# A change to a kernel

A Trainium2 kernel in raw Bass. Each change is traced through the code before it is run; then its result is given, and at the end why.

## The inputs

The reference program's inputs, by name, type and shape:

~~~text
L0_attn_x: float32 [8, 512, 128]
L0_attn_W_qkv: float32 [384, 128]
L0_attn_W_out: float32 [128, 128]
L0_ffn_W_r: float32 [128, 128]
L0_ffn_W_k: float32 [128, 128]
L0_ffn_W_v: float32 [128, 128]
L0_ffn_mu_r: float32 [128]
L0_ffn_mu_k: float32 [128]
~~~

## The kernel

This version passes the check below. Parts that the changes do not touch are left out, as marked.

~~~python
import concourse.bass as bass
from concourse import mybir
from contextlib import ExitStack
B, T, D = 8, 512, 128
H, HD = 16, 8
G = 4
NG = H // G
NB = T // 128
NN = B * NG
PARTS = 3
KR = PARTS * PARTS * HD
KM = KR + PARTS
VW = 32
# ... lines 14 to 27 stand in the diff
        def sb(name, shape, dt=f32):
            return ctx.enter_context(nc.sbuf_tensor(name, shape, dt))
        def sem(name):
            return ctx.enter_context(nc.semaphore(name))
        ident = sb("ident", [128, 128])
        ident_b = sb("ident_b", [128, 128], bf16)
        mask = sb("mask", [128, 128])
# ... lines 35 to 41 stand in the diff
        wo_t = sb("wo_t", [128, 128])
        ffn_t = sb("ffn_t", [128, 3, 128])
        mu = sb("mu", [128, 2])
        mu_rest = sb("mu_rest", [128, 2])
        z_all = sb("z_all", [128, B * NB, 128])
        v_all = sb("v_all", [128, B * NB, 128])
        stats = sb("stats", [128, B * NB, 6])
        mean = sb("mean", [128, B * NB])
        rstd = sb("rstd", [128, B * NB])
# ... lines 51 to 61 stand in the diff
        ka = sb("ka", [KM, NG, G * T], bf16)
        vs = sb("vs", [128, NG, NB, G, VW])
        probs = sb("probs", [128, 2, 10, 512])
        nmax = sb("nmax", [128, 2, G * NB])
        nmax_rest = sb("nmax_rest", [128, G * NB])
        nsplit = sb("nsplit", [128, 2, 128], bf16)
        nmax_t = sb("nmax_t", [PARTS * G * NB, 2, 128], bf16)
        o_raw = sb("o_raw", [128, T])
        den_inv = sb("den_inv", [128, NB, G])
        o_tok = sb("o_tok", [128, NB, H, HD])
        o_t = sb("o_t", [128, T])
        x1 = sb("x1", [128, 2, NB, 128])
# ... lines 74 to 103 stand in the diff
        mid_done = [sem(f"mid_done_{u}") for u in "qk"]
        lo_done = [sem(f"lo_done_{u}") for u in "qk"]
        parked = [[sem(f"parked_{u}{s}") for s in range(2)] for u in "qk"]
        qk_ld = [sem(f"qk_ld{c}") for c in range(NG)]
        max_ld = [sem(f"max_ld{c}") for c in range(NG)]
# ... lines 109 to 122 stand in the diff
                    step(b, c)
            with eng.Fori(1, B - 1) as b:
                for c in range(NG):
                    step(b, c)
            for c in range(NG):
                step(B - 1, c)
        def ahead(b, c, lead):
            bb, cc = b + (c + lead) // NG, (c + lead) % NG
            n = NG * bb + cc
            if isinstance(n, int) and not 0 <= n < NN:
                return None
            return n, bb, cc
# ... lines 135 to 166 stand in the diff
                    n, bb, cc = g
                    if not isinstance(b, int) or b >= 0:
                        sp.wait_ge(S["p2_ready"], 10 * (n - 3))
                    def rows(parts, lo, hi):
                        return parts[bb, cc, lo:hi].rearrange("a (d g) t -> (a d) (g t)", g=G)
                    for r in range(PARTS):
                        at = 24 * r
                        sp.dma_start(ka[at:at + 24, cc, :], rows(k_parts, 0, 3)).then_inc(qk_ld[cc], 16)
                        n1 = 3 - r
                        sp.dma_start(qa[at:at + 8 * n1, cc, :], rows(q_parts, r, 3)).then_inc(qk_ld[cc], 16)
                        if r:
                            sp.dma_start(qa[at + 8 * n1:at + 24, cc, :], rows(q_parts, 0, r)).then_inc(qk_ld[cc], 16)
                g = ahead(b, c, 2)
                if g:
                    n, bb, cc = g
                    sp.wait_ge(S["mt_ready"], n + 1)
                    for p in range(PARTS):
                        sp.dma_start(qa[KR + p:KR + p + 1, cc, :].rearrange("o (x q) -> o x q", q=128),
                                     nmax_t[16 * p:16 * p + 16, cc % 2, :]).then_inc(max_ld[cc], 16)
# ... lines 186 to 226 stand in the diff
                    pe.wait_ge(qk_ld[cc], 16 * 8 * (bb + 1))
                if not (isinstance(n, int) and n == 0 and t < 2):
                    pe.wait_ge(S["p1_reduced"], 6 * n + t - 1)
                i, g0, heads, per = P1[t]
                keys = 128 * (i + 1)
                for h in range(heads):
                    at = 512 * (h // per) + keys * (h % per)
# ... lines 234 to 267 left out
            def av(g, j):
                n, bb, cc = g
# ... lines 270 to 272 left out
                    pe.wait_ge(S["o_ready"], n)
                for h in range(G):
                    mm = pe.matmul(ps_o[32 * h:32 * h + 32, 128 * j:T], vs[:, cc, j, h, :],
# ... lines 276 to 287 stand in the diff
                pe.transpose(ps_m[:, 0:64].bitcast(bf16), nsplit[:, cc % 2, :], ident_b[:, :]).then_inc(S["mt_ps"], 1)
            def o_transposes(g):
                n, bb, cc = g
                pe.wait_ge(S["o_ready"], n + 1)
                for j in range(NB):
                    mm = pe.transpose(ps_m[:, 128 * j:128 * j + 128], o_raw[:, 128 * j:128 * j + 128], ident[:, :])
                mm.then_inc(S["ot_raw_ps"], 1)
            def step(b, c):
                new, scored, mult, maxed, post = (ahead(b, c, k) for k in (4, 2, 1, 3, 0))
# ... lines 297 to 302 left out
                def pv(j):
                    if mult:
# ... lines 305 to 320 stand in the diff
                p1(2)
                p2(4)
# ... lines 323 to 330 stand in the diff
                    mm.then_inc(S["otok_ps"], 1)
                p1(4)
# ... lines 333 to 337 left out
                if post and c == NG - 1:
                    pe.wait_ge(S["ot_ready"], post[1] + 1)
                    for j in range(NB):
                        mm = pe.matmul(ps_m[:, 128 * j:128 * j + 128], o_t[:, 128 * j:128 * j + 128],
                                       wo_t[:, :], start=True, stop=True)
                    mm.then_inc(S["y_ps"], 1)
# ... lines 344 to 417 stand in the diff
                    if not scored:
                        return
                    n, bb, cc = scored
                    for t in range(t0, t1):
                        if t == 0 and not (isinstance(n, int) and n < 2):
                            act.wait_ge(S["av_done"], n - 1)
                        act.wait_ge(S["p2_ready"], 10 * n + t + 1)
                        act.activation(probs[:, cc % 2, t, :], bank[t % 2][:, :], ACT.Exp,
                                       scale=SCALE).then_inc(S["exp_done"], 1)
                exps(0, 7)
                if post and c == NG - 1:
                    act.wait_ge(S["otok_ps"], post[1] + 1)
                    act.wait_ge(S["y_ps"], post[1])
                    copy(o_t[:, :], ps_m[:, :]).then_inc(S["ot_ready"], 1)
                exps(7, 9)
                if mult:
# ... lines 434 to 436 left out
                    copy(o_raw[:, :], ps_o[:, :]).then_inc(S["o_ready"], 1)
                exps(9, 10)
            groups(act, step)
            def root(k):
# ... lines 441 to 488 stand in the diff
                    if not new:
                        return
                    n, bb, cc = new
                    if t == 0 and not (isinstance(n, int) and n < 2):
                        dve.wait_ge(S["ns_ready"], n - 1)
                    dve.wait_ge(S["p1_ready"], 6 * n + t + 1)
                    i, g0, heads, per = P1[t]
                    keys = 128 * (i + 1)
                    src = wide[t % 2][:, 0:512 * (heads // per)].rearrange("p (k n) -> p k n", n=512)[:, :, 0:keys * per]
                    dst = nmax[:, cc % 2, :].rearrange("p (g i) -> p g i", i=NB)[:, g0:g0 + heads, i]
                    if per > 1:
# ... lines 500 to 512 stand in the diff
                    o = ps_m[:, :].rearrange("p (j g w) -> p j g w", j=NB, g=G)
                    dve.wait_ge(S["ot_raw_ps"], n + 1)
                    dve.wait_ge(S["o_normed"], n)
                    dve.wait_ge(S["otok_ps"], bb)
                    dve.reciprocal(den_inv[:, :, :], o[:, :, :, HD]).then_inc(S["den_ready"], 1)
# ... lines 518 to 525 stand in the diff
                        dve.wait_ge(S["z_in"], 16)
                    dve.wait_ge(S["y_ps"], bb + 1)
                    z = z_all[:, bass.ds(bb * NB, NB), :]
                    dve.tensor_tensor(z, ps_m[:, :].rearrange("p (i d) -> p i d", i=NB), z, ALU.add).then_inc(S["z_ready"], 1)
                    dve.wait_ge(S["z_ready"], bb + 1)
                    for j in range(NB):
                        dve.bn_stats(stats[:, bass.ds(bb * NB + j, 1), :].rearrange("p a k -> p (a k)"),
                                     z_all[:, bass.ds(bb * NB + j, 1), :].rearrange("p a d -> p (a d)")).then_inc(S["z_stats"], 1)
            groups(dve, step)
            chain = [0]
            def link(ins):
                chain[0] += 1
                ins.then_inc(S["norm_chain"], 1)
                dve.wait_ge(S["norm_chain"], chain[0])
            def norms(k):
# ... lines 541 to 547 left out
                dve.tensor_tensor(var[:, :], var[:, :], half[:, :], ALU.add).then_inc(S["var_ready"], 1)
                dve.wait_ge(S["std_ready"], k)
                dve.reciprocal(rstd[:, :], std[:, :]).then_inc(S["norm_ready"], 1)
                dve.wait_ge(S["norm_ready"], k)
            dve.wait_ge(S["z_stats"], B * NB)
            norms(1)
            def normalise(n, j, dst):
# ... lines 555 to 594 stand in the diff
        def _(pool):
# ... lines 596 to 613 stand in the diff
                    n, bb, cc = new
                    if not (isinstance(n, int) and n < 4):
                        wait(S["av_done"], n - 3)
                    src = v_all[:, bass.ds(bb * NB, NB), 32 * cc:32 * cc + 32].rearrange("p j (g d) -> p j g d", g=G)
                    pool.tensor_copy(vs[:, cc, :, :, 0:HD], src).then_inc(S["v_slot"], 1)
                if maxed:
                    n, bb, cc = maxed
                    nm, rest_, parts = nmax[:, cc % 2, :], nmax_rest[:, :], nsplit[:, cc % 2, :]
                    wait(S["p1_reduced"], 6 * n + 6)
# ... lines 623 to 631 left out
                if scored:
                    n, bb, cc = scored
# ... lines 634 to 637 left out
                    wait(S["exp_done"], 10 * n + 8)
                    keep_causal(probs[:, cc % 2, 0:8, 0:128])
                    keep_causal(probs[:, cc % 2, 4:8, 384:512])
# ... lines 641 to 658 stand in the diff
    angles = np.outer(np.arange(T, dtype=np.float32), freqs.astype(np.float32)).astype(np.float32)
    d_of_row = np.arange(128) // G % HD
    cos = np.cos(angles).T[d_of_row // 2]
    sin = np.sin(angles).T[d_of_row // 2] * np.where(d_of_row % 2, 1.0, -1.0)[:, None]
    eye = np.eye(128)
    causal = np.triu(np.full((128, 128), NEG), 1)
    return {n: np.ascontiguousarray(a, dtype=np.float32)
            for n, a in (("rope_cos", cos), ("rope_sin", sin), ("eye", eye), ("causal", causal))}
def kernel(L0_attn_x, L0_attn_W_qkv, L0_attn_W_out, L0_ffn_W_r, L0_ffn_W_k, L0_ffn_W_v, L0_ffn_mu_r, L0_ffn_mu_k):
    import numpy as _np
    import concourse.bacc as _bacc
    from concourse import mybir as _mybir
# ... lines 671 to 678 stand in the diff
        args.append(nc.dram_tensor(f"in_{name}", a.shape, _mybir.dt.from_np(a.dtype), kind="ExternalInput").ap())
    for name in ("q_parts", "k_parts"):
        args.append(nc.dram_tensor(name, (B, NG, PARTS, 32, T), _mybir.dt.bfloat16, kind="Internal").ap())
    args.append(nc.dram_tensor("out_0", (B, T, D), _mybir.dt.float32, kind="ExternalOutput").ap())
# ... lines 683 to 685 left out
~~~

## The check

Each version is built for the chip and then run in the instruction-level simulator with its race detector on. The run must end, and the outputs must be finite and agree with the reference within bounds. A version can fail by a data race, a semaphore race, a deadlock, NaN or inf, wrong values, a read of memory that it has not written, or a refusal by the build. The simulator fills memory that was never written with NaN and refuses most reads of bytes that still belong to an earlier tile.

## Change 1, to the kernel above

~~~diff
--- before.py
+++ after.py
@@ -14,14 +14,14 @@
 EPS = 1e-5
 NEG = -3.0e38
 SCALE = float(HD) ** -0.5
-def attention_block(nc, x, w_qkv, w_out, w_r, w_k, w_v, mu_r, mu_k, rope_cos, rope_sin, eye, causal,
+TWO_ONES = 1.0019378662109375
+def attention_block(nc, x, x_t, w_q, w_k, w_v, w_out, w_ffn, mu_r, mu_k, rope_cos, rope_sin, eye, causal,
                     q_parts, k_parts, out):
     f32 = mybir.dt.float32
     bf16 = mybir.dt.bfloat16
     ALU = mybir.AluOpType
     ACT = mybir.ActivationFunctionType
     AX = mybir.AxisListType
-    x_rows = x.rearrange("b (i p) d -> b p i d", p=128)
     out_rows = out.rearrange("b (i p) d -> b p i d", p=128)
     ctx = ExitStack()
     with ctx:
@@ -35,7 +35,6 @@
         mask_b = sb("mask_b", [128, 128], bf16)
         cos = sb("cos", [128, T])
         sin = sb("sin", [128, T])
-        w_rows = sb("w_rows", [128, 7, 128])
         wq_t = sb("wq_t", [128, 2, 128])
         wk_t = sb("wk_t", [128, 2, 128])
         wv_t = sb("wv_t", [128, 128])
@@ -51,11 +50,11 @@
         half = sb("half", [128, B * NB])
         var = sb("var", [128, B * NB])
         std = sb("std", [128, B * NB])
-        x_in = sb("x_in", [128, 2, NB, 128])
+        shift = sb("shift", [128, B * NB])
         xt = sb("xt", [128, 2, T])
         rot_a = sb("rot_a", [128, 2, T])
         rot_b = sb("rot_b", [128, 2, T])
-        rot = sb("rot", [128, 2, T])
+        rot = sb("rot", [128, 2, 2, T])
         rest = sb("rest", [128, 2, T])
         split = sb("split", [128, 2, 2, PARTS, T], bf16)
         qa = sb("qa", [KM, NG, G * T], bf16)
@@ -74,30 +73,28 @@
         x1_t = sb("x1_t", [128, 2, T + 1])
         scaled = sb("scaled", [128, 2, T])
         mixed = sb("mixed", [128, 2, 2, T])
-        k_relu = sb("k_relu", [128, T])
+        k_relu = sb("k_relu", [128, 2, T])
         k_sq = sb("k_sq", [128, 2, T])
-        gate_e = sb("gate_e", [128, T])
-        gate_d = sb("gate_d", [128, T])
-        gate = sb("gate", [128, T])
+        gate = sb("gate", [128, 2, T])
         gated = sb("gated", [128, T])
         bank = [ctx.enter_context(nc.psum_tensor(f"bank{i}", [128, 512], f32)) for i in range(2)]
         wide = [ctx.enter_context(nc.psum_tensor(f"wide{i}", [128, 1024], f32)) for i in range(2)]
         ps_o = ctx.enter_context(nc.psum_tensor("ps_o", [128, 512], f32))
         ps_m = ctx.enter_context(nc.psum_tensor("ps_m", [128, 512], f32))
-        ps_x = ps_m
         ps_qk = [wide[0][:, 0:512], wide[0][:, 512:1024], wide[1][:, 0:512], wide[1][:, 512:1024]]
-        ps_v = ps_o
+        ps_v = [ps_o, ps_m]
+        ps_x1t, ps_fv = bank, [ps_o, ps_m]
+        ps_k, ps_r = [wide[s][:, 0:512] for s in range(2)], [wide[s][:, 512:1024] for s in range(2)]
         S = {n: sem(n) for n in (
-            "weights_in consts_in z_in mu_in fills ident_cast w_ps w_ready mu_ready "
-            "xt_ps xt_ready proj_done q_mul qs_mul k_mul ks_mul q_ps qs_ps k_ps ks_ps "
-            "v_ps v_ready "
+            "weights_in late_weights_in consts_in rope_in z_in mu_in fills ka_ones ident_cast mu_ready "
+            "q_mul qs_mul k_mul ks_mul q_ps qs_ps k_ps ks_ps v_ps v_ready "
             "p1_ready p1_reduced ns_chain ns_ready mt_ps mt_ready "
             "p2_ready exp_done v_slot mask_done av_done o_ready ot_raw_ps den_ready o_normed "
             "otok_ps ot_ready y_ps z_ready z_stats "
-            "norm_chain var_ready std_ready norm_ready x1_ready x1_ps x1t_ready scaled_r scaled_k "
-            "mix_r mix_k kps rps relu_done sq_done exp_gate gate_one gate_inv vps2 gated_done z2_ready "
-            "z2_stats out_ready stored").split()}
-        x_in_ld = [sem(f"x_in_ld{s}") for s in range(2)]
+            "norm_chain var_ready std_ready norm_ready x1_ready x1_ps x1t_ready scaled "
+            "mix_r mix_k fk_ps r_ps relu_done sq_done gate_ready fv_ps gated_done z2_ready "
+            "z2_stats shift_ready out_ready out_ready_act stored").split()}
+        xt_ld = [sem(f"xt_ld{s}") for s in range(2)]
         rot_done = [sem(f"rot_done_{u}") for u in "qk"]
         hi_done = [sem(f"hi_done_{u}") for u in "qk"]
         rest_done = [sem(f"rest_done_{u}") for u in "qk"]
@@ -109,14 +106,22 @@
         block = ctx.enter_context(nc.Block())
         mul_of = [S["q_mul"], S["qs_mul"], S["k_mul"], S["ks_mul"]]
         ps_of = [S["q_ps"], S["qs_ps"], S["k_ps"], S["ks_ps"]]
-        def pairs(eng, turn):
-            for s in range(2):
-                turn(s, 0, s, True)
+        def turns(eng, turn, lead):
+            for m in range(-lead, 2):
+                turn(m, m // 2, m % 2)
             with eng.Fori(1, B // 2 - 1) as i:
                 for s in range(2):
-                    turn(2 * i + s, i, s, True)
-            for s in range(2):
-                turn(B - 2 + s, B // 2 - 1, s, s == 0)
+                    turn(2 * i + s, i, s)
+            for m in range(B - 2, B):
+                turn(m, m // 2, m % 2)
+        def batch(m, i, s, lead):
+            n = m + lead
+            if isinstance(n, int) and not 0 <= n < B:
+                return None
+            return n, i + (s + lead) // 2, (s + lead) % 2
+        def after(eng, semaphore, value):
+            if not (isinstance(value, int) and value <= 0):
+                eng.wait_ge(semaphore, value)
         def groups(eng, step):
             for b in (-1, 0):
                 for c in range(NG):
@@ -135,32 +140,38 @@
         P1 = [(3, 0, 2, 1), (3, 2, 2, 1), (2, 0, 2, 1), (2, 2, 2, 1), (1, 0, 4, 2), (0, 0, 4, 4)]
         @block.sync
         def _(sp):
-            sp.dma_start(w_rows[:, 0:3, :], w_qkv.rearrange("(a p) c -> p a c", p=128)).then_inc(S["weights_in"], 16)
+            sp.dma_start(wq_t[:, :, :], w_q).then_inc(S["weights_in"], 16)
+            sp.dma_start(xt[:, 0, :], x_t[:, 0:T]).then_inc(xt_ld[0], 16)
+            sp.dma_start(wk_t[:, :, :], w_k).then_inc(S["weights_in"], 16)
+            sp.dma_start(wv_t[:, :], w_v).then_inc(S["weights_in"], 16)
+            sp.dma_start(cos[:, :], rope_cos).then_inc(S["rope_in"], 16)
+            sp.dma_start(sin[:, :], rope_sin).then_inc(S["rope_in"], 16)
+            sp.dma_start(xt[:, 1, :], x_t[:, T:2 * T]).then_inc(xt_ld[1], 16)
             sp.dma_start(ident[:, :], eye).then_inc(S["consts_in"], 16)
-            for s in range(2):
-                sp.dma_start(x_in[:, s], x_rows[s]).then_inc(x_in_ld[s], 16)
-            for a, w in ((3, w_out), (4, w_r), (5, w_k), (6, w_v)):
-                sp.dma_start(w_rows[:, a, :], w).then_inc(S["weights_in"], 16)
             sp.dma_start(mask[:, :], causal).then_inc(S["consts_in"], 16)
-            sp.dma_start(cos[:, :], rope_cos).then_inc(S["consts_in"], 16)
-            sp.dma_start(sin[:, :], rope_sin).then_inc(S["consts_in"], 16)
+            sp.dma_start(wo_t[:, :], w_out).then_inc(S["late_weights_in"], 16)
+            sp.dma_start(ffn_t[:, :, :], w_ffn).then_inc(S["late_weights_in"], 16)
             sp.dma_start(mu[:, 0:1], mu_r.rearrange("(p a) -> p a", a=1)).then_inc(S["mu_in"], 16)
             sp.dma_start(mu[:, 1:2], mu_k.rearrange("(p a) -> p a", a=1)).then_inc(S["mu_in"], 16)
             sp.dma_start(z_all[:, :, :], x.rearrange("b (i p) d -> p (b i) d", p=128)).then_inc(S["z_in"], 16)
-            def park(n, i, s, more):
-                if more and not (isinstance(n, int) and n >= B - 2):
-                    sp.wait_ge(S["xt_ps"], n + 1)
-                    sp.dma_start(x_in[:, s], x_rows[n + 2]).then_inc(x_in_ld[s], 16)
-                for u, parts in enumerate((q_parts, k_parts)):
-                    sp.wait_ge(lo_done[u], n + 1)
-                    for c in range(NG):
-                        sp.dma_start(parts[n, c].rearrange("a p t -> p a t"),
-                                     split[32 * c:32 * c + 32, u, s]).then_inc(parked[u][s], 16)
-            pairs(sp, park)
+            def park(m, i, s):
+                new, done = batch(m, i, s, 2), batch(m, i, s, 0)
+                if done and new:
+                    n, ii, ss = new
+                    sp.wait_ge(S["v_ps"], n - 1)
+                    sp.dma_start(xt[:, ss, :], x_t[:, bass.ds(n * T, T)]).then_inc(xt_ld[ss], 16)
+                if done:
+                    n, ii, ss = done
+                    for u, parts in enumerate((q_parts, k_parts)):
+                        sp.wait_ge(lo_done[u], n + 1)
+                        for c in range(NG):
+                            sp.dma_start(parts[n, c].rearrange("a p t -> p a t"),
+                                         split[32 * c:32 * c + 32, u, ss]).then_inc(parked[u][ss], 16)
+            turns(sp, park, 1)
             for u in range(2):
                 for s in range(2):
                     sp.wait_ge(parked[u][s], 16 * NG * (B // 2))
-            sp.wait_ge(S["fills"], 4)
+            sp.wait_ge(S["ka_ones"], 1)
             def feed(b, c):
                 g = ahead(b, c, 4)
                 if g:
@@ -186,41 +197,32 @@
             groups(sp, feed)
             with sp.Fori(0, B) as b:
                 sp.wait_ge(S["out_ready"], b + 1)
+                sp.wait_ge(S["out_ready_act"], b + 1)
                 sp.dma_start(out_rows[b], z_all[:, bass.ds(b * NB, NB), :]).then_inc(S["stored"], 16)
             sp.wait_ge(S["stored"], 16 * B)
         @block.tensor
         def _(pe):
-            pe.wait_ge(S["weights_in"], 16 * 5)
-            pe.wait_ge(S["consts_in"], 16 * 4)
-            for a in range(7):
-                mm = pe.transpose((bank[0] if a < 4 else bank[1])[:, 128 * (a % 4):128 * (a % 4) + 128],
-                                  w_rows[:, a, :], ident[:, :])
-            mm.then_inc(S["w_ps"], 1)
-            def x_transposes(n, i, s):
-                pe.wait_ge(x_in_ld[s], 16 * (i + 1))
-                pe.wait_ge(S["xt_ready"], n)
+            pe.wait_ge(S["weights_in"], 16 * 3)
+            def project(m, i, s):
+                new = batch(m, i, s, 1)
+                if not new:
+                    return
+                n, ii, ss = new
+                pe.wait_ge(xt_ld[ss], 16 * (ii + 1))
+                for a, w in enumerate((wq_t[:, 0, :], wq_t[:, 1, :], wk_t[:, 0, :], wk_t[:, 1, :])):
+                    after(pe, mul_of[a], n)
+                    pe.matmul(ps_qk[a], w, xt[:, ss, :], start=True, stop=True).then_inc(ps_of[a], 1)
+                after(pe, S["v_ready"], n - 1)
                 for j in range(NB):
-                    mm = pe.transpose(ps_x[:, 128 * j:128 * j + 128], x_in[:, s, j, :], ident[:, :])
-                mm.then_inc(S["xt_ps"], 1)
-            def project(n, i, s, more):
-                pe.wait_ge(S["xt_ready"], n + 1)
-                for a, w in enumerate((wq_t[:, 0, :], wq_t[:, 1, :], wk_t[:, 0, :], wk_t[:, 1, :])):
-                    pe.wait_ge(mul_of[a], n)
-                    pe.matmul(ps_qk[a], w, xt[:, s, :], start=True, stop=True).then_inc(ps_of[a], 1)
-                    if a == 1 and more:
-                        x_transposes(n + 1, i + s, 1 - s)
-                pe.wait_ge(S["v_ready"], n)
-                for j in range(NB):
-                    mm = pe.matmul(ps_v[:, 128 * j:128 * j + 128], xt[:, s, 128 * j:128 * j + 128],
+                    mm = pe.matmul(ps_v[ss][:, 128 * j:128 * j + 128], xt[:, ss, 128 * j:128 * j + 128],
                                    wv_t[:, :], start=True, stop=True)
                 mm.then_inc(S["v_ps"], 1)
-            x_transposes(0, 0, 0)
-            pe.wait_ge(S["w_ready"], 9)
-            pairs(pe, project)
+            turns(pe, project, 1)
             for m in mul_of:
                 pe.wait_ge(m, B)
             pe.wait_ge(S["v_ready"], B)
             pe.wait_ge(S["ident_cast"], 2)
+            pe.wait_ge(S["late_weights_in"], 32)
             def p1_tile(g, t):
                 n, bb, cc = g
                 if t == 0:
@@ -276,12 +278,6 @@
                                    p_block(cc % 2, h, j), start=(j == 0), stop=(j == NB - 1))
                 if j == NB - 1:
                     mm.then_inc(S["av_done"], 1)
-            def small_bank_free(b, c):
-                g = ahead(b, c, 0)
-                if g:
-                    pe.wait_ge(S["o_normed"], g[0])
-                    if c == 0:
-                        pe.wait_ge(S["z_ready"], g[1])
             def max_transpose(g):
                 n, bb, cc = g
                 pe.wait_ge(S["ns_ready"], n + 1)
@@ -305,16 +301,16 @@
                         av(mult, j)
                 p2(0)
                 p1(0)
-                small_bank_free(b, c)
-                if maxed:
-                    max_transpose(maxed)
                 p2(1)
                 pv(0)
                 p1(1)
                 p2(2)
-                if maxed:
-                    pe.wait_ge(S["mt_ready"], maxed[0] + 1)
                 if post:
+                    after(pe, S["o_normed"], post[0])
+                    last = post[0] + 3
+                    pe.wait_ge(S["mt_ready"], min(last, NN) if isinstance(last, int) else last)
+                    if c == 0:
+                        after(pe, S["z_ready"], post[1])
                     o_transposes(post)
                 p2(3)
                 pv(1)
@@ -323,8 +319,15 @@
                 p1(3)
                 p2(5)
                 pv(2)
+                if post:
+                    pe.wait_ge(S["o_normed"], post[0] + 1)
+                if maxed:
+                    if not post:
+                        after(pe, S["mt_ready"], maxed[0])
+                    max_transpose(maxed)
                 if post and c == NG - 1:
-                    pe.wait_ge(S["o_normed"], post[0] + 1)
+                    if maxed:
+                        pe.wait_ge(S["mt_ready"], maxed[0] + 1)
                     for j in range(NB):
                         mm = pe.transpose(ps_m[:, 128 * j:128 * j + 128],
                                           o_tok[:, j].rearrange("p h d -> p (h d)"), ident[:, :])
@@ -344,74 +347,56 @@
                 p2(9)
             groups(pe, step)
             pe.wait_ge(S["z_ready"], B)
-            def channel_mix(n, i, s, more):
-                xk = wide[s][:, 0:512]
-                rv = wide[s][:, 512:1024]
-                pe.wait_ge(S["x1_ready"], n + 1)
-                pe.wait_ge(S["relu_done"], n)
-                for j in range(NB):
-                    mm = pe.transpose(xk[:, 128 * j:128 * j + 128], x1[:, s, j, :], ident[:, :])
-                mm.then_inc(S["x1_ps"], 1)
-                pe.wait_ge(S["mix_r"], n + 1)
-                pe.wait_ge(S["gated_done"], n)
-                for j in range(NB):
-                    mm = pe.matmul(rv[:, 128 * j:128 * j + 128], mixed[:, s, 0, 128 * j:128 * j + 128],
-                                   ffn_t[:, 0, :], start=True, stop=True)
-                mm.then_inc(S["rps"], 1)
-                pe.wait_ge(S["mix_k"], n + 1)
-                pe.matmul(xk, ffn_t[:, 1, :], mixed[:, s, 1, :], start=True, stop=True).then_inc(S["kps"], 1)
-                pe.wait_ge(S["sq_done"], n + 1)
-                pe.wait_ge(S["exp_gate"], n + 1)
-                for j in range(NB):
-                    mm = pe.matmul(rv[:, 128 * j:128 * j + 128], k_sq[:, s, 128 * j:128 * j + 128],
-                                   ffn_t[:, 2, :], start=True, stop=True)
-                mm.then_inc(S["vps2"], 1)
-            pairs(pe, channel_mix)
+            def channel_mix(m, i, s):
+                new, mid, old = (batch(m, i, s, k) for k in (2, 1, 0))
+                if new:
+                    n, _, ss = new
+                    pe.wait_ge(S["x1_ready"], n + 1)
+                    after(pe, S["x1t_ready"], n - 1)
+                    for j in range(NB):
+                        mm = pe.transpose(ps_x1t[ss][:, 128 * j:128 * j + 128], x1[:, ss, j, :], ident[:, :])
+                    mm.then_inc(S["x1_ps"], 1)
+                if mid:
+                    n, _, ss = mid
+                    pe.wait_ge(S["mix_r"], n + 1)
+                    after(pe, S["gate_ready"], n - 1)
+                    for j in range(NB):
+                        mm = pe.matmul(ps_r[ss][:, 128 * j:128 * j + 128], mixed[:, ss, 0, 128 * j:128 * j + 128],
+                                       ffn_t[:, 0, :], start=True, stop=True)
+                    mm.then_inc(S["r_ps"], 1)
+                    pe.wait_ge(S["mix_k"], n + 1)
+                    after(pe, S["relu_done"], n - 1)
+                    pe.matmul(ps_k[ss], ffn_t[:, 1, :], mixed[:, ss, 1, :], start=True, stop=True).then_inc(S["fk_ps"], 1)
+                if old:
+                    n, _, ss = old
+                    pe.wait_ge(S["sq_done"], n + 1)
+                    after(pe, S["gated_done"], n - 1)
+                    for j in range(NB):
+                        mm = pe.matmul(ps_fv[ss][:, 128 * j:128 * j + 128], k_sq[:, ss, 128 * j:128 * j + 128],
+                                       ffn_t[:, 2, :], start=True, stop=True)
+                    mm.then_inc(S["fv_ps"], 1)
+            turns(pe, channel_mix, 2)
         @block.scalar
         def _(act):
             def copy(dst, src):
                 return act.activation(dst, src, ACT.Copy)
-            act.wait_ge(S["w_ps"], 1)
-            for a, w in ((0, wq_t), (1, wk_t)):
-                src = bank[0][:, 128 * a:128 * a + 128].rearrange("p (c g d) -> p c g d", g=G, d=HD)
-                for c in range(NG):
-                    plain = w[:, 0, 32 * c:32 * c + 32].rearrange("p (d g) -> p g d", g=G)
-                    first = copy(plain, src[:, c])
-                    if c == NG - 1:
-                        first.then_inc(S["w_ready"], 1)
-                    swap = w[:, 1, 32 * c:32 * c + 32].rearrange("p (e f g) -> p g e f", f=2, g=G)
-                    pair = src[:, c].rearrange("p g (e f) -> p g e f", f=2)
-                    for f in range(2):
-                        last = copy(swap[:, :, :, f], pair[:, :, :, 1 - f])
-                        if c == NG - 1:
-                            last.then_inc(S["w_ready"], 1)
-            copy(wv_t[:, :], bank[0][:, 256:384]).then_inc(S["w_ready"], 1)
-            copy(wo_t[:, :], bank[0][:, 384:512]).then_inc(S["w_ready"], 1)
-            copy(ffn_t[:, :, :], bank[1][:, 0:384].rearrange("p (a n) -> p a n", a=3)).then_inc(S["w_ready"], 1)
-            def evacuate_xt(n, i, s):
-                act.wait_ge(S["xt_ps"], n + 1)
-                if not (isinstance(n, int) and n < 2):
-                    act.wait_ge(S["v_ps"], n - 1)
-                copy(xt[:, s, :], ps_x[:, :]).then_inc(S["xt_ready"], 1)
-            def split_parts(n, i, s, more):
+            def split_parts(m, i, s):
+                new, old = batch(m, i, s, 1), batch(m, i, s, 0)
                 for u in range(2):
-                    act.wait_ge(rot_done[u], n + 1)
-                    act.wait_ge(parked[u][s], 16 * NG * i)
-                    copy(split[:, u, s, 0], rot[:, u, :]).then_inc(hi_done[u], 1)
-                    if u == 0 and more:
-                        evacuate_xt_next(n, i, s)
-                for u in range(2):
-                    act.wait_ge(rest_done[u], n + 1)
-                    copy(split[:, u, s, 1], rest[:, u, :]).then_inc(mid_done[u], 1)
-                act.wait_ge(S["v_ps"], n + 1)
-                copy(v_all[:, bass.ds(n * NB, NB), :].rearrange("p i d -> p (i d)"), ps_v[:, :]).then_inc(S["v_ready"], 1)
-            def evacuate_xt_next(n, i, s):
-                act.wait_ge(S["xt_ps"], n + 2)
-                if not (isinstance(n, int) and n < 1):
-                    act.wait_ge(S["v_ps"], n)
-                copy(xt[:, 1 - s, :], ps_x[:, :]).then_inc(S["xt_ready"], 1)
-            evacuate_xt(0, 0, 0)
-            pairs(act, split_parts)
+                    if new:
+                        n, ii, ss = new
+                        act.wait_ge(rot_done[u], n + 1)
+                        after(act, parked[u][ss], 16 * NG * ii)
+                        copy(split[:, u, ss, 0], rot[:, ss, u, :]).then_inc(hi_done[u], 1)
+                    if old:
+                        n, ii, ss = old
+                        act.wait_ge(rest_done[u], n + 1)
+                        copy(split[:, u, ss, 1], rest[:, u, :]).then_inc(mid_done[u], 1)
+                if new:
+                    n, ii, ss = new
+                    act.wait_ge(S["v_ps"], n + 1)
+                    copy(v_all[:, bass.ds(n * NB, NB), :].rearrange("p i d -> p (i d)"), ps_v[ss][:, :]).then_inc(S["v_ready"], 1)
+            turns(act, split_parts, 1)
             def step(b, c):
                 scored, mult, post = (ahead(b, c, k) for k in (2, 1, 0))
                 def exps(t0, t1):
@@ -441,48 +426,65 @@
                 act.wait_ge(S["var_ready"], k)
                 act.activation(std[:, :], var[:, :], ACT.Sqrt).then_inc(S["std_ready"], 1)
             root(1)
-            def mix(n, i, s, more):
-                xk = wide[s][:, 0:512]
-                rv = wide[s][:, 512:1024]
-                act.wait_ge(S["x1_ps"], n + 1)
-                if not (isinstance(n, int) and n < 2):
-                    act.wait_ge(S["mix_k"], n - 1)
-                copy(x1_t[:, s, 1:T + 1], xk).then_inc(S["x1t_ready"], 1)
-                act.wait_ge(S["x1t_ready"], n + 1)
-                act.wait_ge(S["mu_ready"], 1)
-                act.wait_ge(S["mix_r"], n)
-                act.activation(scaled[:, 0, :], x1_t[:, s, 1:T + 1], ACT.Copy, scale=mu[:, 0:1]).then_inc(S["scaled_r"], 1)
-                act.wait_ge(S["rps"], n + 1)
-                act.wait_ge(S["gate_one"], n)
-                act.activation(gate_e[:, :], rv, ACT.Exp, scale=-1.0).then_inc(S["exp_gate"], 1)
-                act.wait_ge(S["kps"], n + 1)
-                act.wait_ge(S["sq_done"], n)
-                act.activation(k_relu[:, :], xk, ACT.Relu).then_inc(S["relu_done"], 1)
-            pairs(act, mix)
+            act.wait_ge(S["mu_in"], 32)
+            def mix(m, i, s):
+                new, mid = (batch(m, i, s, k) for k in (2, 1))
+                if new:
+                    n, _, ss = new
+                    act.wait_ge(S["x1_ps"], n + 1)
+                    after(act, S["mix_k"], n - 1)
+                    copy(x1_t[:, ss, 1:T + 1], ps_x1t[ss][:, :]).then_inc(S["x1t_ready"], 1)
+                if mid:
+                    n, _, ss = mid
+                    act.wait_ge(S["r_ps"], n + 1)
+                    after(act, S["gated_done"], n - 1)
+                    act.activation(gate[:, ss, :], ps_r[ss], ACT.Sigmoid).then_inc(S["gate_ready"], 1)
+                    act.wait_ge(S["fk_ps"], n + 1)
+                    after(act, S["sq_done"], n - 1)
+                    act.activation(k_relu[:, ss, :], ps_k[ss], ACT.Relu).then_inc(S["relu_done"], 1)
+                if new:
+                    act.wait_ge(S["x1t_ready"], new[0] + 1)
+                    for a, name in enumerate(("mix_r", "mix_k")):
+                        after(act, S[name], new[0])
+                        act.activation(scaled[:, a, :], x1_t[:, ss_of(new), 1:T + 1], ACT.Copy,
+                                       scale=mu[:, a:a + 1]).then_inc(S["scaled"], 1)
+            def ss_of(g):
+                return g[2]
+            turns(act, mix, 2)
             root(2)
+            act.wait_ge(S["shift_ready"], 1)
+            with act.Fori(0, B) as b:
+                at = b * NB + 3
+                z = z_all[:, bass.ds(at, 1), :].rearrange("p a d -> p (a d)")
+                act.activation(z, z, ACT.Identity, scale=rstd[:, bass.ds(at, 1)],
+                               bias=shift[:, bass.ds(at, 1)]).then_inc(S["out_ready_act"], 1)
         @block.vector
         def _(dve):
             dve.memset(vs[:, :, :, :, :], 1.0).then_inc(S["fills"], 1)
             dve.memset(x1_t[:, :, 0:1], 0.0).then_inc(S["fills"], 1)
             dve.memset(nsplit[:, :, :], 0.0).then_inc(S["fills"], 1)
-            dve.memset(ka[64:KM, :, :], 1.0).then_inc(S["fills"], 1)
-            dve.wait_ge(S["consts_in"], 16 * 4)
-            dve.wait_ge(S["mu_in"], 32)
+            dve.wait_ge(S["rope_in"], 32)
+            def rotate(m, i, s):
+                new, old = batch(m, i, s, 1), batch(m, i, s, 0)
+                for u in range(2):
+                    if new:
+                        n = new[0]
+                        for a in (2 * u, 2 * u + 1):
+                            dve.wait_ge(ps_of[a], n + 1)
+                            after(dve, rot_done[u], n)
+                            dst, table = ((rot_a, cos), (rot_b, sin))[a % 2]
+                            dve.tensor_tensor(dst[:, u, :], ps_qk[a], table[:, :], ALU.mult).then_inc(mul_of[a], 1)
+                    if old:
+                        n, _, ss = old
+                        dve.wait_ge(hi_done[u], n + 1)
+                        after(dve, lo_done[u], n)
+                        dve.tensor_tensor(rest[:, u, :], rot[:, ss, u, :], split[:, u, ss, 0], ALU.subtract).then_inc(rest_done[u], 1)
+            turns(dve, rotate, 1)
+            dve.wait_ge(S["consts_in"], 32)
             dve.tensor_copy(ident_b[:, :], ident[:, :]).then_inc(S["ident_cast"], 1)
             dve.tensor_copy(mask_b[:, :], mask[:, :]).then_inc(S["ident_cast"], 1)
+            dve.wait_ge(S["mu_in"], 32)
             dve.tensor_scalar(mu_rest[:, :], mu[:, :], -1.0, 1.0, ALU.mult, ALU.add).then_inc(S["mu_ready"], 1)
-            def rotate(n, i, s, more):
-                for a in range(4):
-                    u = a // 2
-                    dve.wait_ge(ps_of[a], n + 1)
-                    dve.wait_ge(rot_done[u], n)
-                    dst, table = ((rot_a, cos), (rot_b, sin))[a % 2]
-                    dve.tensor_tensor(dst[:, u, :], ps_qk[a], table[:, :], ALU.mult).then_inc(mul_of[a], 1)
-                for u in range(2):
-                    dve.wait_ge(hi_done[u], n + 1)
-                    dve.wait_ge(lo_done[u], n)
-                    dve.tensor_tensor(rest[:, u, :], rot[:, u, :], split[:, u, s, 0], ALU.subtract).then_inc(rest_done[u], 1)
-            pairs(dve, rotate)
             def step(b, c):
                 new, maxed, post = (ahead(b, c, k) for k in (4, 3, 0))
                 def reduce(t):
@@ -500,13 +502,6 @@
                         src = wide[t % 2][:, 0:keys * heads].rearrange("p (h m) -> p h m", m=keys)
                     dve.tensor_reduce(dst, src, AX.X, ALU.max, negate=True).then_inc(S["p1_reduced"], 1)
                 reduce(0)
-                if maxed:
-                    n, bb, cc = maxed
-                    dve.wait_ge(S["mt_ps"], n + 1)
-                    if not (isinstance(n, int) and n < 2):
-                        b2, c2 = bb + (cc - 2) // NG, (cc - 2) % NG
-                        dve.wait_ge(max_ld[c2], 16 * PARTS * (b2 + 1))
-                    dve.tensor_copy(nmax_t[:, cc % 2, :], ps_m[0:PARTS * G * NB, 0:64].bitcast(bf16)).then_inc(S["mt_ready"], 1)
                 reduce(1)
                 if post:
                     n, bb, cc = post
@@ -518,8 +513,17 @@
                     dve.wait_ge(S["den_ready"], n + 1)
                     dve.tensor_tensor(o_tok[:, :, G * cc:G * cc + G, :], o[:, :, :, 0:HD],
                                       den_inv[:, :, :].unsqueeze(3).to_broadcast((128, NB, G, HD)), ALU.mult).then_inc(S["o_normed"], 1)
-                for t in range(2, 6):
-                    reduce(t)
+                reduce(2)
+                reduce(3)
+                if maxed:
+                    n, bb, cc = maxed
+                    dve.wait_ge(S["mt_ps"], n + 1)
+                    if not (isinstance(n, int) and n < 2):
+                        b2, c2 = bb + (cc - 2) // NG, (cc - 2) % NG
+                        dve.wait_ge(max_ld[c2], 16 * PARTS * (b2 + 1))
+                    dve.tensor_copy(nmax_t[:, cc % 2, :], ps_m[0:PARTS * G * NB, 0:64].bitcast(bf16)).then_inc(S["mt_ready"], 1)
+                reduce(4)
+                reduce(5)
                 if post and c == NG - 1:
                     bb = post[1]
                     if isinstance(bb, int) and bb == 0 or not isinstance(bb, int):
@@ -555,40 +559,43 @@
                 at = n * NB + j
                 return dve.tensor_scalar(dst, z_all[:, bass.ds(at, 1), :].rearrange("p a d -> p (a d)"),
                                          mean[:, bass.ds(at, 1)], rstd[:, bass.ds(at, 1)], ALU.subtract, ALU.mult)
-            def mix(n, i, s, more):
-                rv = wide[s][:, 512:1024]
-                if not (isinstance(n, int) and n < 2):
-                    dve.wait_ge(S["z2_ready"], n - 1)
-                    dve.wait_ge(S["x1_ps"], n - 1)
-                for j in range(NB):
-                    last = normalise(n, j, x1[:, s, j, :])
-                last.then_inc(S["x1_ready"], 1)
-                if not (isinstance(n, int) and n < 2):
-                    dve.wait_ge(S["kps"], n - 1)
-                dve.wait_ge(S["scaled_r"], n + 1)
-                dve.scalar_tensor_tensor(out=mixed[:, s, 0, :], in0=x1_t[:, s, 0:T], scalar=mu_rest[:, 0:1],
-                                         in1=scaled[:, 0, :], op0=ALU.mult, op1=ALU.add).then_inc(S["mix_r"], 1)
-                dve.wait_ge(S["scaled_k"], n + 1)
-                dve.scalar_tensor_tensor(out=mixed[:, s, 1, :], in0=x1_t[:, s, 0:T], scalar=mu_rest[:, 1:2],
-                                         in1=scaled[:, 1, :], op0=ALU.mult, op1=ALU.add).then_inc(S["mix_k"], 1)
-                dve.wait_ge(S["exp_gate"], n + 1)
-                dve.wait_ge(S["gate_inv"], n)
-                dve.tensor_scalar(gate_d[:, :], gate_e[:, :], 1.0, None, ALU.add).then_inc(S["gate_one"], 1)
-                dve.wait_ge(S["gate_one"], n + 1)
-                dve.reciprocal(gate[:, :], gate_d[:, :]).then_inc(S["gate_inv"], 1)
-                dve.wait_ge(S["gate_inv"], n + 1)
-                dve.wait_ge(S["vps2"], n + 1)
-                dve.wait_ge(S["z2_ready"], n)
-                dve.tensor_tensor(gated[:, :], rv, gate[:, :], ALU.mult).then_inc(S["gated_done"], 1)
-                dve.wait_ge(S["z2_ready"], n + 1)
-                for j in range(NB):
-                    dve.bn_stats(stats[:, bass.ds(n * NB + j, 1), :].rearrange("p a k -> p (a k)"),
-                                 z_all[:, bass.ds(n * NB + j, 1), :].rearrange("p a d -> p (a d)")).then_inc(S["z2_stats"], 1)
-            pairs(dve, mix)
+            dve.wait_ge(S["mu_ready"], 1)
+            def mix(m, i, s):
+                new, old = batch(m, i, s, 2), batch(m, i, s, 0)
+                if new:
+                    n, _, ss = new
+                    after(dve, S["z2_ready"], n - 1)
+                    after(dve, S["x1_ps"], n - 1)
+                    for j in range(NB):
+                        last = normalise(n, j, x1[:, ss, j, :])
+                    last.then_inc(S["x1_ready"], 1)
+                if old:
+                    n, _, ss = old
+                    dve.wait_ge(S["fv_ps"], n + 1)
+                    dve.wait_ge(S["gate_ready"], n + 1)
+                    after(dve, S["z2_ready"], n)
+                    dve.tensor_tensor(gated[:, :], ps_fv[ss][:, :], gate[:, ss, :], ALU.mult).then_inc(S["gated_done"], 1)
+                if new:
+                    n, _, ss = new
+                    after(dve, S["fk_ps"], n - 1)
+                    for a, name in enumerate(("mix_r", "mix_k")):
+                        dve.wait_ge(S["scaled"], 2 * n + a + 1)
+                        dve.scalar_tensor_tensor(out=mixed[:, ss, a, :], in0=x1_t[:, ss, 0:T],
+                                                 scalar=mu_rest[:, a:a + 1], in1=scaled[:, a, :],
+                                                 op0=ALU.mult, op1=ALU.add).then_inc(S[name], 1)
+                if old:
+                    n, _, ss = old
+                    dve.wait_ge(S["z2_ready"], n + 1)
+                    for j in range(NB):
+                        dve.bn_stats(stats[:, bass.ds(n * NB + j, 1), :].rearrange("p a k -> p (a k)"),
+                                     z_all[:, bass.ds(n * NB + j, 1), :].rearrange("p a d -> p (a d)")).then_inc(S["z2_stats"], 1)
+            turns(dve, mix, 2)
             dve.wait_ge(S["z2_stats"], B * NB)
             norms(2)
+            link(dve.tensor_tensor(half[:, :], mean[:, :], rstd[:, :], ALU.mult))
+            dve.tensor_scalar(shift[:, :], half[:, :], -1.0, None, ALU.mult).then_inc(S["shift_ready"], 1)
             with dve.Fori(0, B) as b:
-                for j in range(NB):
+                for j in range(3):
                     last = normalise(b, j, z_all[:, bass.ds(b * NB + j, 1), :].rearrange("p a d -> p (a d)"))
                 last.then_inc(S["out_ready"], 1)
         @block.gpsimd
@@ -596,18 +603,24 @@
             def wait(semaphore, value):
                 pool.wait_ge(semaphore, value)
                 pool.nop(nofuse=True)
-            def rotate(n, i, s, more):
+            pool.memset(ka[64:KM, :, :].bitcast(f32), TWO_ONES).then_inc(S["ka_ones"], 1)
+            pool.wait_ge(S["ka_ones"], 1)
+            def rotate(m, i, s):
+                new, old = batch(m, i, s, 1), batch(m, i, s, 0)
                 for u in range(2):
-                    pool.wait_ge(mul_of[2 * u], n + 1)
-                    pool.wait_ge(mul_of[2 * u + 1], n + 1)
-                    pool.wait_ge(rest_done[u], n)
-                    pool.tensor_tensor(rot[:, u, :], rot_a[:, u, :], rot_b[:, u, :], ALU.add).then_inc(rot_done[u], 1)
-                for u in range(2):
-                    pool.wait_ge(mid_done[u], n + 1)
-                    pool.tensor_tensor(split[:, u, s, 2], rest[:, u, :], split[:, u, s, 1], ALU.subtract).then_inc(lo_done[u], 1)
-            pairs(pool, rotate)
+                    if new:
+                        n, _, ss = new
+                        pool.wait_ge(mul_of[2 * u], n + 1)
+                        pool.wait_ge(mul_of[2 * u + 1], n + 1)
+                        after(pool, rest_done[u], n - 1)
+                        pool.tensor_tensor(rot[:, ss, u, :], rot_a[:, u, :], rot_b[:, u, :], ALU.add).then_inc(rot_done[u], 1)
+                    if old:
+                        n, _, ss = old
+                        pool.wait_ge(mid_done[u], n + 1)
+                        pool.tensor_tensor(split[:, u, ss, 2], rest[:, u, :], split[:, u, ss, 1], ALU.subtract).then_inc(lo_done[u], 1)
+            turns(pool, rotate, 1)
             pool.wait_ge(S["v_ready"], B)
-            pool.wait_ge(S["fills"], 4)
+            pool.wait_ge(S["fills"], 3)
             def step(b, c):
                 new, maxed, scored = (ahead(b, c, k) for k in (4, 3, 2))
                 if new:
@@ -641,18 +654,19 @@
                     wait(S["exp_done"], 10 * n + 10)
                     keep_causal(probs[:, cc % 2, 8:10, :].rearrange("p t (k q) -> p (t k) q", k=2)[:, :, 0:128])
             groups(pool, step)
-            def mix(n, i, s, more):
-                pool.wait_ge(S["x1t_ready"], n + 1)
-                wait(S["mix_k"], n)
-                pool.tensor_scalar(scaled[:, 1, :], x1_t[:, s, 1:T + 1], mu[:, 1:2], None, ALU.mult).then_inc(S["scaled_k"], 1)
-                pool.wait_ge(S["relu_done"], n + 1)
-                if not (isinstance(n, int) and n < 2):
-                    pool.wait_ge(S["vps2"], n - 1)
-                pool.tensor_tensor(k_sq[:, s, :], k_relu[:, :], k_relu[:, :], ALU.mult).then_inc(S["sq_done"], 1)
-                pool.wait_ge(S["gated_done"], n + 1)
-                pool.tensor_tensor(z_all[:, bass.ds(n * NB, NB), :].rearrange("p i d -> p (i d)"), gated[:, :],
-                                   x1[:, s].rearrange("p i d -> p (i d)"), ALU.add).then_inc(S["z2_ready"], 1)
-            pairs(pool, mix)
+            def mix(m, i, s):
+                mid, old = batch(m, i, s, 1), batch(m, i, s, 0)
+                if mid:
+                    n, _, ss = mid
+                    pool.wait_ge(S["relu_done"], n + 1)
+                    after(pool, S["fv_ps"], n - 1)
+                    pool.tensor_tensor(k_sq[:, ss, :], k_relu[:, ss, :], k_relu[:, ss, :], ALU.mult).then_inc(S["sq_done"], 1)
+                if old:
+                    n, _, ss = old
+                    pool.wait_ge(S["gated_done"], n + 1)
+                    pool.tensor_tensor(z_all[:, bass.ds(n * NB, NB), :].rearrange("p i d -> p (i d)"), gated[:, :],
+                                       x1[:, ss].rearrange("p i d -> p (i d)"), ALU.add).then_inc(S["z2_ready"], 1)
+            turns(pool, mix, 2)
 def shape_constants():
     import numpy as np
     freqs = np.float32(1.0) / np.float32(10000.0) ** (np.arange(0, HD, 2, dtype=np.float32) / np.float32(HD))
@@ -671,8 +685,16 @@
     from concourse.bass_utils import run_bass_kernel_spmd as _run
     nc = _bacc.Bacc("TRN2", target_bir_lowering=False, num_devices=1)
     arrays, args = {}, []
-    given = [("x", L0_attn_x), ("w_qkv", L0_attn_W_qkv), ("w_out", L0_attn_W_out), ("w_r", L0_ffn_W_r),
-             ("w_k", L0_ffn_W_k), ("w_v", L0_ffn_W_v), ("mu_r", L0_ffn_mu_r), ("mu_k", L0_ffn_mu_k)]
+    wq, wk, wv = (_np.asarray(L0_attn_W_qkv)[D * a:D * a + D] for a in range(3))
+    order = _np.arange(D).reshape(NG, G, HD).transpose(0, 2, 1)
+    swapped = order.reshape(NG, HD // 2, 2, G)[:, :, ::-1]
+    rows = _np.stack([order.reshape(-1), swapped.reshape(-1)])
+    given = [("x", L0_attn_x), ("x_t", _np.asarray(L0_attn_x).reshape(B * T, D).T),
+             ("w_q", wq[rows].transpose(2, 0, 1)), ("w_k", wk[rows].transpose(2, 0, 1)), ("w_v", wv.T),
+             ("w_out", _np.asarray(L0_attn_W_out).T),
+             ("w_ffn", _np.stack([_np.asarray(L0_ffn_W_r).T, _np.asarray(L0_ffn_W_k).T,
+                                  _np.asarray(L0_ffn_W_v).T], axis=1)),
+             ("mu_r", L0_ffn_mu_r), ("mu_k", L0_ffn_mu_k)]
     for name, a in given + list(shape_constants().items()):
         a = _np.ascontiguousarray(a)
         arrays[f"in_{name}"] = a
~~~

### Trace

1. Hunks in order.
- Signature and constants: host-transposed x_t, w_q, w_k, w_v and w_ffn come in, plus TWO_ONES.
- Buffers: w_rows, x_in, gate_e and gate_d go. rot, k_relu and gate get two slots. shift is new. x1 stays `[128, 2, NB, 128]`.
- PSUM names: ps_v = [ps_o, ps_m], ps_x1t = bank, ps_fv = [ps_o, ps_m], and ps_k/ps_r are halves of wide.
- `pairs` becomes `turns`/`batch`/`after`, with leads 1 and 2.
- sync: direct weight loads, xt loads, and park with lead 1.
- tensor: weight and x transposes go, project is pipelined, and the ps_m users are reordered in step.
- tensor channel_mix: three stages, new/mid/old.
- scalar: split_parts pipelined, Sigmoid gate, both scaled halves, and a final Identity for block 3.
- vector: rotate pipelined, max copy moved after reduce(3), mix with new/old, and shift.
- gpsimd: ka ones by f32 memset, rotate pipelined, and mix with mid/old.
- host: permuted and transposed arrays.

2. Space per partition. Removed are 3584 (w_rows) + 4096 (x_in) + 4096 (gate_e, gate_d) bytes. Added are 4096 (rot) + 2048 + 2048 + 128 bytes. The total shrinks, and PSUM has the same tensors: 1+1+2+2+1+1 = 8 banks.

3. Is TWO_ONES right? bf16 1.0 is 0x3F80. The word 0x3F803F80 is 1 + 16256/8388608 = 1.0019378662109375, so each f32 holds two bf16 ones. The memset covers rows 64..74, and the DMAs later rewrite rows 64..71. `sp.wait_ge(S["ka_ones"], 1)` precedes every feed, which orders both.

4. Index arithmetic of `turns`. With lead 1, m=-1 gives i=-1, s=1, and batch(...,1) gives n=0, i=0, slot 0. m=0 gives n=1, slot 1. The Fori has i=1,2, so m=2..5. Then m=6,7 follow, and m=7 with lead 1 gives n=8, hence None. Eight batches run at each stage. With lead 2 the loop reaches n=7 at m=5, which is still in range.

5. First phase, xt. Loads of batches 0 and 1 come first. park m=0 waits `v_ps` >= 1 and loads batch 2 into slot 0; PE has by then finished the q, k and v matmuls of batch 0, because matmuls complete in program order. PE for n=2 waits xt_ld[0] >= 32, and the second +16 was issued only after the first had been consumed. No increments mix there.

6. First phase, rot/rest/split.
- DVE m=-1 multiplies batch 0, pool adds into rot slot 0, and ACT writes hi and copies v (v_ready 1).
- m=0, u=0: DVE multiplies batch 1 after rot_done[0] >= 1, then subtracts batch 0 after hi_done[0] >= 1. Pool writes rot slot 1, then waits mid_done[0] >= 1. ACT writes hi of batch 1, then mid of batch 0 after rest_done[0] >= 1. All advance.
- m=1: pool refills rot slot 0 after `after(pool, rest_done[u], n - 1)`, value 1, and that subtraction itself followed ACT's hi copy.
- ACT waits parked[u][0] >= 64 for n=2. park m=0 issues exactly four DMAs per u after lo_done[u] >= 1. The increments for the next use of that slot come only after this wait.
- ps_v[0] is rewritten at n=2 after v_ready >= 1.
The phase drains.

7. Middle phase, ps_m. Step n (post=n) has PE wait o_normed >= n and mt_ready >= min(n+3, 32). The previous step's maxed is n+2, which raises mt_ready to n+3, so that count is reachable. o_transposes follow; at c=0 `z_ready` >= b guards the previous y. Then o_normed >= n+1 precedes max_transpose, and at c=3 mt_ready >= n+4 precedes the o_tok transposes. At n=29 the minimum gives 32, which is the full count.

8. Can the moved max copy stall step n? DVE reaches it after reduce(3), which needs p1(3). PE issues p1(3) before max_transpose, and p1(3) needs only p1_reduced of tiles 0 and 1. The o_normed wait is fed by DVE before reduce(2). PE's ns_ready wait depends on pool's maxed part, fed by reductions of the previous step. Pool lines 623 to 631 and 634 to 637 are left out, and nothing is claimed of them. The printed lines show no cycle.

9. Channel-mix phase entry. PE waits z_ready B; DVE's z_ready follows all its reductions, so wide and ps_m are free. DVE norms(1) runs, then `turns(dve, mix, 2)` starts at m=-2.

10. Trip m=-2, new n=0.
- DVE normalises into x1 slot 0 (x1_ready 1), and both `after` values are -1, hence skipped.
- PE transposes, ACT copies x1_t and makes scaled 1 and 2, and DVE makes mix_r 1 and mix_k 1. The mix_k wait of ACT has value 0 for the first batch, so nothing blocks.

11. Trip m=-1, new n=1, mid n=0.
- DVE: `after(dve, S["z2_ready"], n - 1)` has value 0, skipped; x1 slot 1 is written. old is batch(-1,-1,1,0), n=-1, so None: no gated product.
- PE: r_ps 1, fk_ps 1. ACT: gate_ready 1, relu_done 1. Pool: sq_done 1; its old is None too.

12. Trip m=0, new n=2, old n=0. DVE executes the new branch first: `after(dve, S["z2_ready"], n - 1)` is now a wait for z2_ready >= 1. Who raises z2_ready? Pool's old branch, after `pool.wait_ge(S["gated_done"], n + 1)`, which is gated_done >= 1. Who raises gated_done? Only DVE's `dve.tensor_tensor(gated[:, :], ps_fv[ss][:, :], gate[:, ss, :], ALU.mult)`, in the old branch of the same m=0 turn, which stands after the waiting new branch. Neither earlier turn had an old batch, by steps 10 and 11.

13. Could the wait be met otherwise? z2_ready appears as an increment only in pool's mix; the z_ready of the middle phase is another semaphore. Lines 541 to 547 inside norms are left out, but the printed norm code handles var, std and rstd, and the new waits count z2_ready per batch. VectorE's queue is strict FIFO per the Trainium skill (TensorE: Matmul & The Clock Gate), so the later product cannot overtake the blocked wait. The wait is also a real hazard guard: x1 slot 0 still holds batch 0, which pool must read for z2. The lead is two batches over two slots, with the new write placed before the old consumption.

14. State at the stop: PE does old n=0 only after its own new branch, whose `pe.wait_ge(S["x1_ready"], n + 1)` needs 3, also from the blocked DVE. So fv_ps stays at 0. ACT waits x1_ps >= 3. Pool runs mid n=1 once relu_done reaches 2, if ACT gets there, and then stops at gated_done. Sync waits out_ready >= 1. Every engine ends up blocked.

15. Remaining places, briefly. The final Identity of block 3 reads rstd and shift after shift_ready, and DVE touches blocks 0..2 only, so they are disjoint. Sigmoid from PSUM to an SBUF f32 tile is an ordinary activation. w_q as [128, 2, 128] from rows of shape [2, 128] transposed (2, 0, 1) matches wq_t. None of these fails earlier.

16. Weighing: the first two phases trace clean, while the cycle DVE (z2_ready) to pool (gated_done) to DVE closes on every schedule at m=0 of the last phase. The forecast is a hang there, before any output is stored.

Verdict before the run: it deadlocks (chance of passing: 3 in 100).

### Result

The version deadlocked.

~~~text
DeadlockException: Deadlock detected!
simulate(): machine quiescent with 7 timeline(s) still parked — deadlock:
  Core 0: PE waits for DVE, DVE waits for PL, PL waits for ACT, ACT waits for PE.
  The program has branches, so an instruction said to be still to come may never run.
  Core 0: PE is stuck at I-1925 (EventSemaphore, just before kernel.py:357): x1_ready (Sem144) is 2 and must be >= 3. DVE I-3271 (TensorScalarPtr, kernel.py:560) would add 1, but comes 4 instructions after I-3267, where DVE is stuck; 3 more instructions would add to it.
  Core 0: DVE is stuck at I-3267 (EventSemaphore, just before kernel.py:560): z2_ready (Sem157) is 0 and must be >= 1. PL I-4155 (TensorTensor, kernel.py:667) would add 1, but comes 1 instruction after I-4153, where PL is stuck; 5 more instructions would add to it.
  Core 0: PL is stuck at I-4153 (TensorTensor, kernel.py:663): relu_done (Sem152) is 1 and must be >= 2. ACT I-2584 (Activation, kernel.py:444) would add 1, but comes 3 instructions after I-2579, where ACT is stuck; 4 more instructions would add to it.
  Core 0: ACT is stuck at I-2579 (EventSemaphore, just before kernel.py:382): x1_ps (Sem145) is 2 and must be >= 3. PE I-1929 (Matmult, kernel.py:357) would add 1, but comes 4 instructions after I-1925, where PE is stuck; 3 more instructions would add to it.
  Core 0: SP is stuck at I-437 (EventSemaphore, just before kernel.py:201): out_ready (Sem160) is 0 and must be >= 1. DVE I-3677 (TensorScalarPtr, kernel.py:560) would add 1, but comes 127 instructions after I-3267, where DVE is stuck.
~~~

## Trying a fix

Step 12 found this fault: DVE stops before kernel.py:560 with z2_ready 0 of 1. Step 14 covers PE (x1_ready 2 of 3). ACT (x1_ps 2 of 3) and PL (relu_done 1 of 2) extend it, so the old batch must run first on DVE, PE and PL.

~~~diff
--- before.py
+++ after.py
@@ -350,4 +350,12 @@
             def channel_mix(m, i, s):
                 new, mid, old = (batch(m, i, s, k) for k in (2, 1, 0))
+                if old:
+                    n, _, ss = old
+                    pe.wait_ge(S["sq_done"], n + 1)
+                    after(pe, S["gated_done"], n - 1)
+                    for j in range(NB):
+                        mm = pe.matmul(ps_fv[ss][:, 128 * j:128 * j + 128], k_sq[:, ss, 128 * j:128 * j + 128],
+                                       ffn_t[:, 2, :], start=True, stop=True)
+                    mm.then_inc(S["fv_ps"], 1)
                 if new:
                     n, _, ss = new
@@ -368,12 +376,4 @@
                     after(pe, S["relu_done"], n - 1)
                     pe.matmul(ps_k[ss], ffn_t[:, 1, :], mixed[:, ss, 1, :], start=True, stop=True).then_inc(S["fk_ps"], 1)
-                if old:
-                    n, _, ss = old
-                    pe.wait_ge(S["sq_done"], n + 1)
-                    after(pe, S["gated_done"], n - 1)
-                    for j in range(NB):
-                        mm = pe.matmul(ps_fv[ss][:, 128 * j:128 * j + 128], k_sq[:, ss, 128 * j:128 * j + 128],
-                                       ffn_t[:, 2, :], start=True, stop=True)
-                    mm.then_inc(S["fv_ps"], 1)
             turns(pe, channel_mix, 2)
         @block.scalar
@@ -563,4 +563,10 @@
             def mix(m, i, s):
                 new, old = batch(m, i, s, 2), batch(m, i, s, 0)
+                if old:
+                    n, _, ss = old
+                    dve.wait_ge(S["fv_ps"], n + 1)
+                    dve.wait_ge(S["gate_ready"], n + 1)
+                    after(dve, S["z2_ready"], n)
+                    dve.tensor_tensor(gated[:, :], ps_fv[ss][:, :], gate[:, ss, :], ALU.mult).then_inc(S["gated_done"], 1)
                 if new:
                     n, _, ss = new
@@ -570,10 +576,4 @@
                         last = normalise(n, j, x1[:, ss, j, :])
                     last.then_inc(S["x1_ready"], 1)
-                if old:
-                    n, _, ss = old
-                    dve.wait_ge(S["fv_ps"], n + 1)
-                    dve.wait_ge(S["gate_ready"], n + 1)
-                    after(dve, S["z2_ready"], n)
-                    dve.tensor_tensor(gated[:, :], ps_fv[ss][:, :], gate[:, ss, :], ALU.mult).then_inc(S["gated_done"], 1)
                 if new:
                     n, _, ss = new
@@ -657,4 +657,9 @@
             def mix(m, i, s):
                 mid, old = batch(m, i, s, 1), batch(m, i, s, 0)
+                if old:
+                    n, _, ss = old
+                    pool.wait_ge(S["gated_done"], n + 1)
+                    pool.tensor_tensor(z_all[:, bass.ds(n * NB, NB), :].rearrange("p i d -> p (i d)"), gated[:, :],
+                                       x1[:, ss].rearrange("p i d -> p (i d)"), ALU.add).then_inc(S["z2_ready"], 1)
                 if mid:
                     n, _, ss = mid
@@ -662,9 +667,4 @@
                     after(pool, S["fv_ps"], n - 1)
                     pool.tensor_tensor(k_sq[:, ss, :], k_relu[:, ss, :], k_relu[:, ss, :], ALU.mult).then_inc(S["sq_done"], 1)
-                if old:
-                    n, _, ss = old
-                    pool.wait_ge(S["gated_done"], n + 1)
-                    pool.tensor_tensor(z_all[:, bass.ds(n * NB, NB), :].rearrange("p i d -> p (i d)"), gated[:, :],
-                                       x1[:, ss].rearrange("p i d -> p (i d)"), ALU.add).then_inc(S["z2_ready"], 1)
             turns(pool, mix, 2)
 def shape_constants():
~~~

At turn m the old batch needs only sq_done and gate_ready m+1, both raised in turn m-1. PE then raises fv_ps, DVE gated_done, PL z2_ready, and DVE may refill the x1 slot; PE's transposes and ACT follow. Every wait, count and buffer stays as it was, so no space is added and each two-slot guard holds. The remaining risk is a second fault in the final normalisation, which has not run yet. Chance of passing: 88 in 100.

The patched version passed the check.

The run confirms the patch: the old batch now goes first on DVE, PE and Pool, and the outputs agree; nothing was run on a chip. It cures the fault. Pool's mid product now queues behind `gated_done`. "needs only sq_done and gate_ready m+1" is false: PE also waits `gated_done` and DVE `z2_ready`, both met by earlier turns. "must run first" is too strong: more `x1` slots, with the wait shifted to match, would also break the cycle.

## Why change 1 failed

The rule comes from the code: an engine must not wait for something that follows from its own later instruction. The starting kernel had the same wait value, but each of its turns finished its own batch, so the product for n-2 preceded the wait. A chip would hang too, since the waits are in the program and the Trainium skill calls VectorE's queue strict FIFO.

The trace in hindsight. The forecast was right, and step 12 decided it. Step 14 says Pool "then stops at gated_done" only "if ACT gets there", and leaves open what the code decides: ACT does not. ACT's new branch stands before its mid branch, so Pool stops earlier, in its own mid branch. The DVE to Pool to DVE cycle of step 16 is still in the code, behind that earlier stop; reordering DVE alone would not have freed PE or Pool. Step 8 touches left-out Pool lines and says so. The first result settles that the first two phases do not deadlock, since that run reached the last one. The patched version settles that the rest of the change passes the check.

To carry over. When a loop is pipelined with a lead of at least as many batches as a buffer has slots (here two and two), find the first turn in which the new part's wait for a free slot is not skipped. Check whether that wait needs an increment that depends on a later instruction of the same engine, in that turn or a later one. Check this on each engine of the chain.
